# A change to a kernel

A Trainium2 kernel in Tile for eight cores. Each change is traced through the code before it is run; then its result is given, and at the end why.

## The inputs

From the reference program:

~~~python
kernel_name = 'mk_conv_preact_d2_conv_nchw512_r4_cc65c7'
~~~

The reference program's inputs, by name, type and shape, before any split over the cores:

~~~text
x: bfloat16 [32, 128, 16, 16]
L0_conv_grid1: bfloat16 [128, 12]
L0_conv_base_w1: bfloat16 [16, 128]
L0_conv_spline_w1: bfloat16 [16, 128, 8]
L0_conv_scaler1: bfloat16 [16, 128]
L0_conv_grid2: bfloat16 [16, 12]
L0_conv_base_w2: bfloat16 [128, 16]
L0_conv_spline_w2: bfloat16 [128, 16, 8]
L0_conv_scaler2: bfloat16 [128, 16]
L1_conv_w_pw1: bfloat16 [256, 128]
L1_conv_w_pw2: bfloat16 [128, 256]
L1_conv_star_scale: bfloat16 [1]
L1_conv_star_bias: bfloat16 [1]
L1_conv_rw_fc1_w: bfloat16 [64, 128, 1, 1]
L1_conv_rw_fc1_b: bfloat16 [64]
L1_conv_rw_conv_w: bfloat16 [64, 64, 1, 1]
L1_conv_rw_conv_b: bfloat16 [64]
L1_conv_rw_fc2_w: bfloat16 [1024, 64, 1, 1]
L1_conv_rw_fc2_b: bfloat16 [1024]
L1_conv_sp_fc1_w: bfloat16 [64, 128, 3, 3]
L1_conv_sp_fc1_b: bfloat16 [64]
L1_conv_sp_fc2_w: bfloat16 [1024, 64, 3, 3]
L1_conv_sp_fc2_b: bfloat16 [1024]
L1_conv_complex_weights: bfloat16 [16, 9, 4, 2]
L1_conv_spatial_weights: bfloat16 [16, 16, 4]
~~~

## The kernel

This version passes the check below.

~~~python
import contextlib
import ml_dtypes
import numpy as np
import concourse.bass as bass
from concourse import mybir
from concourse.libnrt import PhysicalAddress, get_dma_mask_from_physical, logical_to_physical_core_id
BF = mybir.dt.bfloat16
F32 = mybir.dt.float32
ALU = mybir.AluOpType
ACTF = mybir.ActivationFunctionType
AX = mybir.AxisListType
ALL = [list(range(8))]
FMAX = 3.3895313892515355e38
def input_shard_spec():
    eight = ("core_a", "core_b", "hbm")
    return {
        "x": (eight, None, None, None),
        "L1_conv_sp_fc2_w": (eight, None, None, None),
        "L1_conv_rw_fc2_w": (eight, None, None, None),
    }
def _consts():
    j = np.arange(144)
    jh, jw = j // 9, j % 9
    p = np.arange(256)
    ph, pw = p // 16, p % 16
    th = 2 * np.pi * (np.outer(jh, ph) + np.outer(jw, pw)) / 16
    C, S = np.cos(th), np.sin(th)
    mu = np.where((jw == 0) | (jw == 8), 1.0, 2.0)[:, None] / 256.0
    ident = np.eye(128)
    cs = np.zeros((128, 3, 256))
    cs[:, 0], cs[:, 1] = C[:128], S[:128]
    cs[0:16, 2], cs[16:32, 2] = C[128:], S[128:]
    even = (jh % 2 == 0).astype(np.float64)
    tail = np.zeros(128)
    tail[0:16] = tail[16:32] = even[128:]
    rows = np.stack([even[:128], even[:128], tail], axis=1)[:, :, None]
    cs = np.concatenate([cs[:, :, :128] * rows, cs[:, :, :128] * (1 - rows)], axis=2)
    ident = ident.astype(ml_dtypes.bfloat16)
    cs = cs.reshape(128, 768).astype(ml_dtypes.bfloat16)
    xy = np.zeros((128, 3, 2, 256))
    xy[:, 0, 0], xy[:, 0, 1] = (mu * C)[:128], (-mu * S)[:128]
    xy[:, 1, 0], xy[:, 1, 1] = (mu * S)[:128], (mu * C)[:128]
    xy[0:16, 2, 0], xy[0:16, 2, 1] = (mu * C)[128:], (-mu * S)[128:]
    xy[16:32, 2, 0], xy[16:32, 2, 1] = (mu * S)[128:], (mu * C)[128:]
    xyc = np.ascontiguousarray(
        xy[:, :, :, :128].reshape(128, 6, 8, 16).transpose(2, 0, 1, 3).reshape(1024, 96)
    ).astype(np.float32)
    grp = np.kron(np.eye(32), np.ones((4, 4))) / 4.0
    k = np.arange(128) % 32
    mask = np.stack([(k < 4), (k >= 4) & (k < 8)], axis=1).astype(np.float64)
    own = np.kron(np.eye(4), np.ones((32, 1)))
    cf = np.concatenate([grp, mask, own], axis=1).astype(np.float32)
    return ident, cs, cf, xyc
def kernel(tc, ins, outs):
    nc = tc.nc
    V, A, P, T, SY = nc.vector, nc.scalar, nc.gpsimd, nc.tensor, nc.sync
    out = outs[0][:, :, :, :]
    x = ins["x"][:, :, :, :]
    def g(n):
        h = ins[n]
        return h[tuple(slice(None) for _ in h.shape)]
    id_np, cs_np, cf_np, xy_np = _consts()
    id_d = nc.inline_tensor(id_np, name="kid")
    cs_d = nc.inline_tensor(cs_np, name="kcs")
    cf_d = nc.inline_tensor(cf_np, name="kcf")
    xy_d = nc.inline_tensor(xy_np, name="kxy")
    with contextlib.ExitStack() as stack:
        sb = stack.enter_context(tc.sbuf_pool(name="sb", bufs=1))
        ps = stack.enter_context(tc.psum_pool(name="ps", bufs=1))
        A.preload_act_table_set("natural_log_exp_and_others")
        def st(shape, dt, name):
            return sb.tile(shape, dt, name=name)
        def pt(shape, dt, tag, bufs):
            return ps.tile(shape, dt, name=tag, tag=tag, bufs=bufs)
        everyW = st([128, 8, 640], BF, "everyW")
        everyK = st([128, 8, 128], BF, "everyK")
        eo = st([128, 4, 8, 256], BF, "eo")
        cc = stack.enter_context(tc.collective(replica_groups=ALL, shared_outs=[everyW[:], everyK[:], eo[:]], sems=6))
        wz = st([128, 256], BF, "wz")
        V.memset(wz[:], 0.0)
        ET = mybir.EngineType
        xt = st([128, 4, 256], BF, "xt")
        xr = x.rearrange("b c h w -> c b (h w)")
        SY.dma_start(out=xt[:, 0:2], in_=xr[:, 0:2])
        SY.dma_start(out=xt[:, 2:4], in_=xr[:, 2:4])
        gr1 = st([128, 12], BF, "gr1")
        SY.dma_start(out=gr1[:], in_=g("L0_conv_grid1"))
        cf = st([128, 134], F32, "cf")
        SY.dma_start(out=cf[:], in_=cf_d[:, :])
        gr2 = st([16, 12], BF, "gr2")
        SY.dma_start(out=gr2[:], in_=g("L0_conv_grid2"))
        ident_t = st([128, 128], BF, "ident")
        SY.dma_start(out=ident_t[:], in_=id_d[:, :])
        ident = ident_t[:]
        sb1 = st([16, 2, 128], BF, "sb1")
        SY.dma_start(out=sb1[:, 0], in_=g("L0_conv_scaler1"))
        SY.dma_start(out=sb1[:, 1], in_=g("L0_conv_base_w1"))
        spl1 = st([16, 128, 8], BF, "spl1")
        SY.dma_start(out=spl1[:], in_=g("L0_conv_spline_w1"))
        spw2 = st([128, 576], BF, "spw2")
        SY.dma_start(out=spw2[:], in_=g("L1_conv_sp_fc2_w").rearrange("o i h w -> o (i h w)"))
        spl2 = st([128, 16, 8], BF, "spl2")
        SY.dma_start(out=spl2[:], in_=g("L0_conv_spline_w2"))
        sb2 = st([128, 2, 16], BF, "sb2")
        SY.dma_start(out=sb2[:, 0], in_=g("L0_conv_scaler2"))
        SY.dma_start(out=sb2[:, 1], in_=g("L0_conv_base_w2"))
        rwf2 = st([128, 64], BF, "rwf2")
        SY.dma_start(out=rwf2[:], in_=g("L1_conv_rw_fc2_w").rearrange("o i h w -> o (i h w)"))
        xy = st([128, 3, 2, 16], F32, "xy")
        pid = A.partition_id()
        A.dma_start(out=xy[:].rearrange("p t a b -> p (t a b)"), in_=xy_d[bass.ds(pid * 128, 128), :])
        cw = st([128, 3, 4, 2], BF, "cw")
        V.memset(cw[:], 0.0)
        cwr = g("L1_conv_complex_weights").rearrange("h w f r -> (h w) f r")
        P.dma_start(out=cw[:, 0:2], in_=cwr[0:128].unsqueeze(1).to_broadcast([128, 2, 4, 2]))
        P.dma_start(out=cw[0:16, 2], in_=cwr[128:144])
        P.dma_start(out=cw[16:32, 2], in_=cwr[128:144])
        star = st([128, 2], BF, "star")
        P.dma_start(out=star[:, 0:1], in_=g("L1_conv_star_scale").unsqueeze(0).to_broadcast([128, 1]))
        P.dma_start(out=star[:, 1:2], in_=g("L1_conv_star_bias").unsqueeze(0).to_broadcast([128, 1]))
        cs = st([128, 768], BF, "cs")
        SY.dma_start(out=cs[:], in_=cs_d[:, :])
        spw1 = st([64, 128, 9], BF, "spw1")
        SY.dma_start(out=spw1[:], in_=g("L1_conv_sp_fc1_w").rearrange("o i h w -> o i (h w)"))
        rw1 = st([64, 128], BF, "rw1")
        SY.dma_start(out=rw1[:], in_=g("L1_conv_rw_fc1_w").rearrange("o i h w -> o (i h w)"))
        swr = st([128, 2, 4], BF, "swr")
        SY.dma_start(out=swr[:], in_=g("L1_conv_spatial_weights").rearrange("h w f -> (h w) f").rearrange("(t p) f -> p t f", p=128))
        w1r = st([128, 2, 128], BF, "w1r")
        SY.dma_start(out=w1r[:], in_=g("L1_conv_w_pw1").rearrange("(t p) c -> p t c", p=128))
        w2raw = st([128, 256], BF, "w2raw")
        SY.dma_start(out=w2raw[:], in_=g("L1_conv_w_pw2"))
        bias = st([64, 3], BF, "bias")
        for k, nm in enumerate(("L1_conv_sp_fc1_b", "L1_conv_rw_fc1_b", "L1_conv_rw_conv_b")):
            SY.dma_start(out=bias[:, k:k + 1], in_=g(nm).unsqueeze(1))
        rwc = st([64, 64], BF, "rwc")
        SY.dma_start(out=rwc[:], in_=g("L1_conv_rw_conv_w").rearrange("o i h w -> o (i h w)"))
        b2r = st([16, 128], BF, "b2r")
        SY.dma_start(out=b2r[0:8], in_=g("L1_conv_sp_fc2_b").rearrange("(r c) -> r c", r=8))
        SY.dma_start(out=b2r[8:16], in_=g("L1_conv_rw_fc2_b").rearrange("(r c) -> r c", r=8))
        feat = st([128, 5, 4], BF, "feat")
        V.memset(feat[:], 0.0)
        rfeat = st([128, 4], BF, "rfeat")
        V.memset(rfeat[:], 0.0)
        ra1 = st([128, 3, 11], F32, "ra1")
        V.memset(ra1[:], 1.0)
        ra2 = st([16, 3, 11], F32, "ra2")
        V.memset(ra2[:], 1.0)
        srt = st([128, 4, 32], BF, "srt")
        V.memset(srt[:], 0.0)
        rwcT = st([128, 128], BF, "rwcT")
        V.memset(rwcT[:], 0.0)
        swrep = st([128, 2, 4, 32], BF, "swrep")
        V.memset(swrep[:], 0.0)
        ypad = st([128, 4, 18, 18], BF, "ypad")
        V.memset(ypad[:], 0.0)
        def group_finish(pm, name):
            vv = st([128, 4], F32, name + "vv")
            gm = st([128, 4], F32, name + "gm")
            V.tensor_copy(gm[:], pm)
            V.scalar_tensor_tensor(vv[:], gm[:], -1.0, pm, ALU.mult, ALU.mult)
            return gm, vv
        def group_rstd(vv, pv, name):
            V.scalar_tensor_tensor(vv[:], vv[:], 1e-5, pv, ALU.add, ALU.add)
            rstd = st([128, 4], F32, name + "rs")
            A.activation(rstd[:], vv[:], ACTF.Ln)
            A.activation(rstd[:], rstd[:], ACTF.Exp, scale=-0.5)
            return rstd
        def grid_diffs(gr, ra):
            for k in (1, 2, 3):
                V.tensor_tensor(ra[:, k - 1, 0:12 - k], gr[:, k:12], gr[:, 0:12 - k], ALU.subtract)
        def silu_parallel(src, n, name):
            e = st([n, 4], F32, name + "e")
            A.activation(e[:], src, ACTF.Exp, scale=-1.0)
            A.activation(e[:], e[:], ACTF.Ln, bias=1.0)
            A.activation(e[:], e[:], ACTF.Exp, scale=-1.0)
            o = st([n, 4], BF, name + "o")
            P.tensor_tensor(o[:], src, e[:], ALU.mult)
            return o
        def bsplines(src, n, gr, ra, name):
            xb = src.unsqueeze(2).to_broadcast([n, 4, 12])
            gb = gr[:].unsqueeze(1).to_broadcast([n, 4, 12])
            d = st([n, 4, 12], F32, name + "d")
            V.tensor_tensor(d[:], xb, gb, ALU.subtract)
            c = st([n, 4, 12], F32, name + "c")
            V.tensor_tensor(c[:], xb, gb, ALU.is_ge)
            rv = st([n, 2, 3, 4, 11], F32, name + "rv")
            V.tensor_tensor(
                rv[:, 0],
                d[:, :, 0:11].unsqueeze(1).to_broadcast([n, 3, 4, 11]),
                ra[:].unsqueeze(2).to_broadcast([n, 3, 4, 11]),
                ALU.mult,
            )
            bb = st([n, 4, 11], F32, name + "b0")
            V.tensor_tensor(bb[:], c[:, :, 0:11], c[:, :, 1:12], ALU.is_gt)
            V.tensor_scalar(rv[:, 1, :, :, 0:10], rv[:, 0, :, :, 1:11], -1.0, 1.0, ALU.mult, ALU.add)
            for k in (1, 2, 3):
                m = 11 - k
                tw = st([n, 2, 4, m], F32, name + f"t{k}")
                ba = bb[:]
                pair = bass.AP(tensor=ba.tensor, offset=ba.offset, ap=[ba.ap[0], [1, 2], [m + 1, 4], [1, m]])
                V.tensor_tensor(tw[:], rv[:, :, k - 1, :, 0:m], pair, ALU.mult)
                bb = st([n, 4, m], BF if k == 3 else F32, name + f"b{k}")
                V.tensor_tensor(bb[:], tw[:, 0], tw[:, 1], ALU.add)
            return bb
        def sigmoid(src, n, name):
            e = st([n, 4], F32, name)
            A.activation(e[:], src, ACTF.Exp, scale=-1.0)
            V.tensor_scalar(e[:], e[:], 1.0, None, ALU.add)
            V.reciprocal(e[:], e[:])
            return e
        def small():
            return pt([128, 512], F32, "sm", 2)
        def warm(full, n, cols=256):
            for _ in range(n):
                T.matmul(full[:, 256:256 + cols], wz[:, 0:128], wz[:, 0:cols], start=True, stop=True, skip_group_check=True)
        w9 = spw2[:].rearrange("o (i h w) -> o i h w", h=3, w=3)
        lows = [[(a, b) for a in range(3) for b in range(3)], [(2, b) for b in range(3)], [(0, b) for b in range(3)], [(2, 2)], [(2, 0)]]
        highs = [None, [(a, 2) for a in range(3)], [(a, 0) for a in range(3)], [(0, 2)], [(0, 0)]]
        mineW = st([128, 640], BF, "mineW")
        mineK = st([128, 128], BF, "mineK")
        order = stack.enter_context(contextlib.ExitStack())
        order.enter_context(tc.manual_schedule(engines={ET.PE, ET.DVE, ET.Activation, ET.Pool}))
        dr = st([128, 3, 4, 16], BF, "dr")
        d1 = st([128, 3, 4, 16], F32, "d1")
        d2 = st([128, 3, 4, 16], F32, "d2")
        for a, dd in ((0, d1), (1, d2)):
            P.tensor_tensor(
                dd[:], xy[:, :, a].unsqueeze(2).to_broadcast([128, 3, 4, 16]),
                cw[:, :, :, a].unsqueeze(3).to_broadcast([128, 3, 4, 16]), ALU.mult)
        P.tensor_tensor(dr[:], d1[:], d2[:], ALU.add)
        P.tensor_tensor(spl2[:], spl2[:], sb2[:, 0].unsqueeze(2).to_broadcast([128, 16, 8]), ALU.mult)
        bst = st([128, 4, 6], F32, "bst")
        mv = st([128, 4, 3], F32, "mv")
        junk = st([128, 256], BF, "junk")
        A.activation(junk[:], xt[:, 0], ACTF.Copy, scale=1.0 / 256.0, accum_out=mv[:, 0, 0:1])
        A.activation(junk[:], xt[:, 0], ACTF.Square, scale=1.0 / 16.0, accum_out=mv[:, 0, 2:3])
        for b in range(1, 4):
            V.bn_stats(out=bst[:, b], in_=xt[:, b])
        for b in range(1, 4):
            V.bn_aggr(out=mv[:, b, 0:2], in_=bst[:, b])
        mean, var = mv[:, :, 0], mv[:, :, 1]
        sq = st([128, 4], F32, "sq")
        V.tensor_tensor(sq[:], mean, mean, ALU.mult)
        V.tensor_tensor(mv[:, 1:4, 2], sq[:, 1:4], mv[:, 1:4, 1], ALU.add)
        V.tensor_tensor(mv[:, 0:1, 1], mv[:, 0:1, 2], sq[:, 0:1], ALU.subtract)
        pgf = small()
        warm(pgf, 18)
        pg = pgf[:, 0:8].rearrange("p (b k) -> p b k", k=2)
        T.matmul(pg, cf[:, 0:128], mv[:, :, 0::2], start=True, stop=True)
        grid_diffs(gr1, ra1)
        V.reciprocal(ra1[:], ra1[:])
        tp = pt([128, 10, 16], BF, "tp", 2)
        for k in range(2):
            T.transpose(tp[:, 8 + k], sb1[:, k], ident[0:16, 0:16])
        for k in range(8):
            T.transpose(tp[:, k], spl1[:, :, k], ident[0:16, 0:16])
        phf = small()
        warm(phf, 4)
        gm1, vv1 = group_finish(pg[:, :, 0], "n1")
        dm = st([128, 4], F32, "dm")
        V.tensor_tensor(dm[:], mean, gm1[:], ALU.subtract)
        rs1 = group_rstd(vv1, pg[:, :, 1], "n1")
        scb1 = st([128, 2, 16], BF, "scb1")
        A.copy(scb1[:], tp[:, 8:10])
        dmc = st([128, 4], F32, "dmc")
        V.tensor_scalar(dmc[:], dm[:], FMAX / 512, -FMAX / 512, ALU.min, ALU.max)
        w = st([128, 4], F32, "w")
        V.tensor_tensor(w[:], dm[:], dm[:], ALU.mult)
        V.tensor_tensor(w[:], w[:], var, ALU.add)
        s0 = st([128, 4], F32, "s0")
        V.tensor_tensor(s0[:], dmc[:], rs1[:], ALU.mult)
        si1 = silu_parallel(s0[:], 128, "si1")
        pw0 = pt([128, 128], F32, "big", 4)
        pw1_ = pt([128, 4, 128], F32, "big", 4)
        def prep(ks):
            for k in ks:
                dst = pw0[:] if k == 0 else pw1_[:, k - 1]
                nl = len(lows[k])
                for n in range(nl):
                    a, b = lows[k][n]
                    T.matmul(dst[0:64], w9[:, :, a, b], ident, start=(n == 0), stop=(n == nl - 1), skip_group_check=True)
                    if k > 0:
                        a, b = highs[k][n]
                        T.matmul(dst[64:128], w9[:, :, a, b], ident, start=(n == 0), stop=(n == nl - 1), skip_group_check=True)
        prep((1, 2, 3, 4))
        sw1 = st([128, 8, 16], BF, "sw1")
        bs1 = bsplines(s0[:], 128, gr1, ra1, "k1")
        V.tensor_tensor(sw1[:], tp[:, 0:8], scb1[:, 0].unsqueeze(1).to_broadcast([128, 8, 16]), ALU.mult)
        grid_diffs(gr2, ra2)
        V.reciprocal(ra2[:], ra2[:])
        A.copy(mineW[:, 128:384], pw1_[:, 0:2].rearrange("p a b -> p (a b)"))
        A.copy(mineW[:, 384:640], pw1_[:, 2:4].rearrange("p a b -> p (a b)"))
        sw2 = st([16, 9, 128], BF, "sw2")
        warm(phf, 6)
        ph = phf[0:16, 0:4]
        T.matmul(ph, scb1[:, 1], si1[:], start=True, stop=False)
        for k in range(8):
            T.matmul(ph, sw1[:, k], bs1[:, :, k], start=False, stop=(k == 7))
        tpa = pt([16, 8, 128], BF, "big", 4)
        for k in range(8):
            T.transpose(tpa[:, k], spl2[:, :, k], ident)
        tpb = pt([16, 128], BF, "big", 4)
        T.transpose(tpb[:], sb2[:, 1], ident)
        prep((0,))
        T.matmul(pw0[64:128], rwf2[:], ident, start=True, stop=True, skip_group_check=True)
        sg1 = sigmoid(ph, 16, "sg1")
        s2 = st([16, 4], F32, "s2")
        V.tensor_tensor(s2[:], ph, sg1[:], ALU.mult)
        A.copy(sw2[:, 0:4], tpa[:, 0:4])
        A.copy(sw2[:, 4:8], tpa[:, 4:8])
        A.copy(sw2[:, 8], tpb[:])
        pk = pt([128, 2, 64], F32, "tp", 2)
        for m in range(2):
            for t in range(3):
                n = 32 if t == 2 else 128
                c0 = t * 256 + m * 128
                T.matmul(pk[:, m], cs[0:n, c0:c0 + 128], dr[0:n, t].rearrange("p a b -> p (a b)"), start=(t == 0), stop=(t == 2))
        si2 = silu_parallel(s2[:], 16, "si2")
        A.copy(mineK[:], pk[:].rearrange("p a b -> p (a b)"))
        A.copy(mineW[:, 0:128], pw0[:])
        pzf = small()
        inc = cc.remote_dma_broadcast_einops(everyK[:], mineK[:], remote_sem=cc.sems[5], repeat="R p f -> S p R f")
        cc.wait_inc(cc.sems[5], inc, acquire=[everyK[:]])
        bs2 = bsplines(s2[:], 16, gr2, ra2, "k2")
        pz = pzf[:, 0:4]
        warm(pzf, 2)
        T.matmul(pz, sw2[:, 8], si2[:], start=True, stop=False)
        pg2f = small()
        warm(pg2f, 2)
        for k in range(8):
            T.matmul(pz, sw2[:, k], bs2[:, :, k], start=False, stop=(k == 7))
        ge = sigmoid(pz, 128, "ge")
        wc = st([128, 10, 64], BF, "wc")
        tp = pt([128, 10, 64], BF, "tp", 2)
        for t in range(9):
            T.transpose(tp[:, t], spw1[:, :, t], ident[0:64, 0:64])
        T.transpose(tp[:, 9], rw1[:], ident[0:64, 0:64])
        A.copy(wc[:, 0:5], tp[:, 0:5])
        A.copy(wc[:, 5:10], tp[:, 5:10])
        w1T = st([128, 2, 128], BF, "w1T")
        tp2 = pt([128, 4, 128], BF, "tp", 2)
        for t in range(2):
            T.transpose(tp2[:, t], w1r[:, t], ident)
        for t in range(2):
            T.transpose(tp2[:, 2 + t], w2raw[:, t * 128:(t + 1) * 128], ident)
        A.copy(w1T[:], tp2[:, 0:2])
        w2T = st([128, 2, 128], BF, "w2T")
        A.copy(w2T[:], tp2[:, 2:4])
        warm(pg2f, 8)
        q = st([128, 4], F32, "q")
        V.tensor_tensor(q[:], ge[:], rs1[:], ALU.mult)
        uv = st([128, 2, 4], F32, "uv")
        v1 = st([128, 4], F32, "v1")
        V.scalar_tensor_tensor(v1[:], q[:], 1.0, w[:], ALU.add, ALU.mult)
        V.scalar_tensor_tensor(uv[:, 0], q[:], 1.0, dm[:], ALU.add, ALU.mult)
        V.scalar_tensor_tensor(uv[:, 1], q[:], 1.0, v1[:], ALU.add, ALU.mult)
        Ac = st([128, 4], F32, "Ac")
        V.tensor_scalar(Ac[:], q[:], 1.0, None, ALU.add)
        pg2 = pg2f[:, 0:8].rearrange("p (a b) -> p a b", b=4)
        T.matmul(pg2f[:, 0:8], cf[:, 0:128], uv[:].rearrange("p a b -> p (a b)"), start=True, stop=True)
        tp4 = pt([128, 2, 128], BF, "big", 4)
        T.transpose(tp4[:, 0, 0:16], b2r[:], ident[0:16, 0:16])
        T.transpose(tp4[0:64, 1, 0:64], rwc[:], ident[0:64, 0:64])
        T.transpose(tp4[64:128, 1, 0:64], rwc[:], ident[0:64, 0:64])
        tp3 = pt([128, 2, 128], BF, "big", 4)
        for t in range(2):
            P.tensor_copy(
                swrep[:, t, :, 0:8].rearrange("p b (k f) -> p b k f", f=4),
                swr[:, t].unsqueeze(1).unsqueeze(1).to_broadcast([128, 4, 2, 4]))
            T.transpose(tp3[:, t], swrep[:, t].rearrange("p a b -> p (a b)"), ident)
        inc = cc.remote_dma_broadcast_einops(everyW[:], mineW[:], remote_sem=cc.sems[4], repeat="R p f -> S p R f")
        cc.wait_inc(cc.sems[4], inc, acquire=[everyW[:]])
        plrf = small()
        warm(plrf, 8)
        Bc = st([128, 4], F32, "Bc")
        V.scalar_tensor_tensor(Bc[:], gm1[:], -1.0, q[:], ALU.mult, ALU.mult)
        Am = st([128, 4], F32, "Am")
        V.tensor_tensor(Am[:], Ac[:], gm1[:], ALU.mult)
        x1 = st([128, 4, 256], F32, "x1")
        P.tensor_scalar(x1[:, 0], xt[:, 0], Ac[:, 0:1], Bc[:, 0:1], ALU.mult, ALU.add)
        P.tensor_scalar(x1[:, 1], xt[:, 1], Ac[:, 1:2], Bc[:, 1:2], ALU.mult, ALU.add)
        biasf = st([128, 3], F32, "biasf")
        for h in (slice(0, 64), slice(64, 128)):
            P.tensor_copy(biasf[h], bias[:])
        P.tensor_scalar(x1[:, 2], xt[:, 2], Ac[:, 2:3], Bc[:, 2:3], ALU.mult, ALU.add)
        starf = st([128, 2], F32, "starf")
        P.tensor_copy(starf[:], star[:])
        P.tensor_scalar(x1[:, 3], xt[:, 3], Ac[:, 3:4], Bc[:, 3:4], ALU.mult, ALU.add)
        b2T = st([128, 16], F32, "b2T")
        A.copy(b2T[:], tp4[:, 0, 0:16])
        for h in (slice(0, 64), slice(64, 128)):
            A.copy(rwcT[h, h], tp4[h, 1, 0:64])
        gm2, vv2 = group_finish(pg2[:, 0], "n2")
        rs2 = group_rstd(vv2, pg2[:, 1], "n2")
        V.tensor_tensor(Am[:], Am[:], gm2[:], ALU.add)
        ysc = st([128, 4], F32, "ysc")
        ybi = st([128, 4], F32, "ybi")
        V.tensor_tensor(ysc[:], Ac[:], rs2[:], ALU.mult)
        V.scalar_tensor_tensor(ybi[:], Am[:], -1.0, rs2[:], ALU.mult, ALU.mult)
        w2f = st([128, 2, 128, 4], BF, "w2f")
        P.tensor_copy(w2f[:], w2T[:].unsqueeze(3).to_broadcast([128, 2, 128, 4]))
        A.activation(
            ypad[:, 1, 1:17, 1:17], xt[:, 1].rearrange("p (h w) -> p h w", h=16), ACTF.Identity,
            bias=ybi[:, 1:2], scale=ysc[:, 1:2])
        for b in (0, 2, 3):
            V.tensor_scalar(
                ypad[:, b, 1:17, 1:17], xt[:, b].rearrange("p (h w) -> p h w", h=16),
                ysc[:, b:b + 1], ybi[:, b:b + 1], ALU.mult, ALU.add,
            )
        swb = st([128, 2, 256], BF, "swb")
        for t in range(2):
            A.activation(swb[:, t], tp3[:].rearrange("p a b -> p (a b)"), ACTF.Copy, scale=cf[:, 128 + t:129 + t])
        s1 = st([128, 2, 16, 16], BF, "s1")
        r1 = st([128, 2, 256], BF, "r1")
        r2 = st([128, 2, 256], BF, "r2")
        xp = st([128, 2, 4, 256], BF, "xp")
        tt_ = st([128, 2, 4, 256], BF, "ttmp")
        Tacc = st([128, 2], F32, "Tacc")
        Racc = st([128, 2], F32, "Racc")
        w2r = st([128, 4, 2, 128, 4], BF, "w2r")
        gs_ = st([128, 4, 2, 512], BF, "gs")
        sw_ = st([128, 4, 512], BF, "swm")
        z = st([128, 4, 2, 256], BF, "z")
        o = st([128, 4, 256], BF, "o")
        srT = st([128, 128], BF, "srT")
        swb4 = st([128, 4, 512], BF, "swb4")
        kview = everyK[:].rearrange("p r (m f c) -> p m f r c", m=2, f=4)
        outr = out.rearrange("(r b) c h w -> b c r (h w)", b=4)
        def fc1(p):
            pf = pt([128, 256], F32, "tp", 2)
            for par in range(2):
                T.matmul(pf[64 * par:64 * par + 64], wc[:, 9], ypad[:, 2 * p + par, 1:17, 1:17], start=True, stop=True, skip_group_check=True)
            V.tensor_scalar(r1[:, p], pf[:], biasf[:, 1:2], 0.0, ALU.add, ALU.max)
        def taps(pc, p, ts):
            for t in ts:
                dy, dx = t // 3, t % 3
                for par in range(2):
                    T.matmul(pc[64 * par:64 * par + 64], wc[:, t], ypad[:, 2 * p + par, dy:dy + 16, dx:dx + 16],
                             start=(t == 0), stop=(t == 8), skip_group_check=True)
        def rwconv(p):
            pr = pt([128, 256], F32, "tp", 2)
            for par in range(2):
                h = slice(64 * par, 64 * par + 64)
                T.matmul(pr[h], rwcT[:, h], r1[:, p], start=True, stop=True, skip_group_check=True)
            A.activation(r2[:, p], pr[:], ACTF.Relu, bias=biasf[:, 2:3], accum_out=Racc[:, p:p + 1])
        def s1relu(pc, p):
            A.activation(
                s1[:, p].rearrange("p h w -> p (h w)"), pc[:], ACTF.Relu,
                bias=biasf[:, 0:1], accum_out=Tacc[:, p:p + 1])
        def flat(t, m, p):
            return t[:, m, 2 * p:2 * p + 2].rearrange("p a b -> p (a b)")
        def pw1(p, m):
            pp = pt([128, 512], F32, "big", 4)
            T.matmul(pp[:], w1T[:, m], ypad[:, 2 * p:2 * p + 2, 1:17, 1:17], start=True, stop=True)
            return pp
        def xp_square(p, m):
            tv = flat(tt_, m, p)
            V.tensor_tensor(tv, tv, tv, ALU.mult)
        def xp_affine(p, m):
            P.tensor_scalar(flat(xp, m, p), flat(tt_, m, p), starf[:, 0:1], starf[:, 1:2], ALU.mult, ALU.add)
        def xp_square1(b, m):
            V.tensor_tensor(tt_[:, m, b], tt_[:, m, b], tt_[:, m, b], ALU.mult)
        def xp_affine1(b, m):
            P.tensor_scalar(xp[:, m, b], tt_[:, m, b], starf[:, 0:1], starf[:, 1:2], ALU.mult, ALU.add)
        def xp_affine0(m):
            V.tensor_scalar(xp[:, m, 0], tt_[:, m, 0], starf[:, 0:1], starf[:, 1:2], ALU.mult, ALU.add)
        def feat_dst(q, par, p, lo, hi):
            return feat[64 * q:64 * q + 64, lo:hi, 2 * p + par]
        def feat_rows(par, p):
            h = slice(64 * par, 64 * par + 64)
            with nc.allow_low_precision(reason="bf16 features"):
                V.tensor_reduce(feat_dst(0, par, p, 1, 3), s1[h, p, 0::15, :], AX.X, ALU.add, negate=True)
        def feat_cols(par, p):
            h = slice(64 * par, 64 * par + 64)
            with nc.allow_low_precision(reason="bf16 features"):
                V.tensor_reduce(feat_dst(1, par, p, 1, 3), s1[h, p, :, 0::15].rearrange("i h w -> i w h"), AX.X, ALU.add, negate=True)
        def feat_small(par, p, copy):
            h = slice(64 * par, 64 * par + 64)
            copy(feat_dst(0, par, p, 3, 5), s1[h, p, 0, 0::15])
            copy(feat_dst(1, par, p, 3, 5), s1[h, p, 15, 0::15])
            copy(feat_dst(0, par, p, 0, 1), Tacc[h, p:p + 1])
        def logits(pl, bcol, name):
            lg = st([128, 4, 8], F32, name + "lg")
            V.scalar_tensor_tensor(
                lg[:].rearrange("p f k -> p (f k)").rearrange("p (r b) -> p r b", b=4),
                pl, 1.0 / 256.0, b2T[:, bcol:bcol + 8].unsqueeze(2).to_broadcast([128, 8, 4]), ALU.mult, ALU.add)
            return lg
        def maximum(lg, name):
            mx = st([128, 8], F32, name + "mx")
            V.tensor_reduce(mx[:], lg[:].rearrange("p f k -> p k f"), AX.X, ALU.max)
            return mx
        def exps(lg, mx):
            V.tensor_tensor(lg[:], lg[:], mx[:].unsqueeze(1).to_broadcast([128, 4, 8]), ALU.subtract)
            fl = lg[:].rearrange("p f k -> p (f k)")
            A.activation(fl, fl, ACTF.Exp)
        def sums(lg, name, between=None):
            sm = st([128, 8], F32, name + "sm")
            V.tensor_reduce(sm[:], lg[:].rearrange("p f k -> p k f"), AX.X, ALU.add)
            if between:
                between()
            V.reciprocal(sm[:], sm[:])
            return sm
        def scale_w2(b, t0=0, t1=2, eng=V):
            eng.tensor_tensor(
                w2r[:, b, t0:t1], w2f[:, t0:t1],
                rr[:, t0:t1, b].unsqueeze(2).to_broadcast([128, t1 - t0, 128, 4]), ALU.mult)
        xs = st([128, 4, 2, 2, 128], BF, "xs")
        def fold(b, eng, ts=slice(0, 2)):
            lo, hi = xp[:, ts, b, 0:128], xp[:, ts, b, 128:256]
            eng.tensor_tensor(xs[:, b, ts, 0], lo, hi, ALU.add)
            eng.tensor_tensor(xs[:, b, ts, 1], lo, hi, ALU.subtract)
        def foldp(b, t, m):
            V.tensor_tensor(xs[:, b, t, m], xp[:, t, b, 0:128], xp[:, t, b, 128:256], ALU.subtract if m else ALU.add)
        held = {}
        def gstage(b, ms=(0, 1)):
            for m in ms:
                held[b, m] = pt([128, 512], F32, "big", 4)
                for t in range(2):
                    T.matmul(
                        held[b, m][:].rearrange("p (f d) -> p f d", f=4), xs[:, b, t, m],
                        w2r[:, b, t].rearrange("p d f -> p f d"), start=(t == 0), stop=(t == 1))
        def ghalf(b, t):
            for m in range(2):
                if t == 0:
                    held[b, m] = pt([128, 512], F32, "big", 4)
                T.matmul(
                    held[b, m][:].rearrange("p (f d) -> p f d", f=4), xs[:, b, t, m],
                    w2r[:, b, t].rearrange("p d f -> p f d"), start=(t == 0), stop=(t == 1))
        def gpart(b, t, m):
            T.matmul(
                held[b, m][:].rearrange("p (f d) -> p f d", f=4), xs[:, b, t, m],
                w2r[:, b, t].rearrange("p d f -> p f d"), start=(t == 0), stop=(t == 1))
        def gevac(b):
            for m in range(2):
                A.copy(gs_[:, b, m], held[b, m][:])
        def swstage(b, evac=False):
            pw = pt([128, 512], F32, "big", 4)
            T.matmul(pw[:], srT[:], swb4[:, b], start=True, stop=True)
            if evac:
                A.copy(sw_[:, b], pw[:])
            return pw
        def zstage_direct(b, pw):
            V.tensor_tensor(z[:, b], pw[:].rearrange("p (t q) -> p t q", t=2), xp[:, :, b], ALU.mult)
        def zstage(b, eng=V):
            eng.tensor_tensor(z[:, b], sw_[:, b].rearrange("p (t q) -> p t q", t=2), xp[:, :, b], ALU.mult)
        held_z, held_k = {}, {}
        def z_tile(b):
            if b not in held_z:
                held_z[b] = pt([128, 512], F32, "sm", 2)
            return held_z[b]
        def ke_tile(b):
            if b not in held_k:
                held_k[b] = pt([128, 128], F32, "tp", 2)
            return held_k[b]
        def odd(b):
            return ke_tile(b)[:] if b == 3 else z_tile(b)[:, 256:384]
        def keven(b):
            for f in range(4):
                T.matmul(
                    ke_tile(b)[:].rearrange("p (r c) -> p r c", r=8), gs_[:, b, 0, f * 128:(f + 1) * 128], kview[:, 0, f],
                    start=(f == 0), stop=(f == 3), skip_group_check=True)
        def kodd(b):
            for f in range(4):
                T.matmul(
                    odd(b).rearrange("p (r c) -> p r c", r=8), gs_[:, b, 1, f * 128:(f + 1) * 128], kview[:, 1, f],
                    start=(f == 0), stop=(f == 3), skip_group_check=True)
        def zmix(b, last=True):
            for t in range(2):
                T.matmul(z_tile(b)[:, 0:256], w2T[:, t], z[:, b, t], start=(t == 0), stop=last and t == 1, skip_group_check=True)
        def zkstage(b):
            zmix(b, False)
            for f in range(4):
                T.matmul(
                    z_tile(b)[:, 0:256].rearrange("p (h r c) -> p h r c", h=2, r=8), gs_[:, b, 0, f * 128:(f + 1) * 128],
                    kview[:, 0, f].unsqueeze(1).to_broadcast([128, 2, 8, 16]), start=False, stop=(f == 3), skip_group_check=True)
            kodd(b)
        x1v = x1[:].rearrange("p b (h q) -> p b h q", h=2)
        def add_even(b):
            V.tensor_tensor(x1v[:, b], x1v[:, b], ke_tile(b)[:].unsqueeze(1).to_broadcast([128, 2, 128]), ALU.add)
        def add_z(b):
            V.tensor_tensor(x1[:, b], x1[:, b], z_tile(b)[:, 0:256], ALU.add)
        def add_odd(b):
            V.tensor_tensor(o[:, b, 0:128], x1v[:, b, 0], odd(b), ALU.add)
            V.tensor_tensor(o[:, b, 128:256], x1v[:, b, 1], odd(b), ALU.subtract)
        fc1(0)
        pc0 = pt([128, 256], F32, "big", 4)
        taps(pc0, 0, range(3))
        fc1(1)
        taps(pc0, 0, range(3, 6))
        rwconv(0)
        taps(pc0, 0, range(6, 9))
        rwconv(1)
        for b in range(4):
            V.tensor_scalar(swb4[:, b], swb[:].rearrange("p a b -> p (a b)"), cf[:, 130 + b:131 + b], None, ALU.mult)
        pc1 = pt([128, 256], F32, "big", 4)
        taps(pc1, 1, range(9))
        s1relu(pc0, 0)
        for par in range(2):
            h = slice(64 * par, 64 * par + 64)
            V.tensor_copy(rfeat[64:128].rearrange("i (p r) -> i r p", r=2)[:, par], Racc[h])
        plr = plrf[:, 0:32].rearrange("p (r b) -> p r b", b=4)
        for r in range(8):
            T.matmul(plr[:, r], everyW[:, r, 0:128], rfeat[:], start=True, stop=True)
        pp00 = pw1(0, 0)
        pp01 = pw1(0, 1)
        pp10 = pw1(1, 0)
        feat_rows(0, 0)
        feat_rows(1, 0)
        lgr = logits(plr, 8, "r")
        feat_cols(0, 0)
        feat_cols(1, 0)
        mxr = maximum(lgr, "r")
        s1relu(pc1, 1)
        pp11 = pw1(1, 1)
        feat_small(0, 0, P.tensor_copy)
        feat_small(1, 0, P.tensor_copy)
        feat_small(0, 1, P.tensor_copy)
        feat_small(1, 1, A.copy)
        feat_rows(0, 1)
        exps(lgr, mxr)
        feat_rows(1, 1)
        feat_cols(0, 1)
        feat_cols(1, 1)
        A.activation(flat(tt_, 0, 0), pp00[:], ACTF.Relu)
        smr = sums(lgr, "r")
        rr = st([128, 2, 4, 4], BF, "rr")
        V.tensor_tensor(
            rr[:].rearrange("p t b f -> p (t b) f"), lgr[:].rearrange("p f k -> p k f"),
            smr[:].unsqueeze(2).to_broadcast([128, 8, 4]), ALU.mult)
        A.activation(flat(tt_, 1, 0), pp01[:], ACTF.Relu)
        A.activation(flat(tt_, 1, 0), flat(tt_, 1, 0), ACTF.Square)
        plsf = small()
        warm(plsf, 1)
        pls = plsf[:, 0:32].rearrange("p (r b) -> p r b", b=4)
        for r in range(8):
            for k in range(5):
                T.matmul(pls[:, r], everyW[:, r, k * 128:(k + 1) * 128], feat[:, k], start=(k == 0), stop=(k == 4))
        dum = small()
        warm(dum, 6)
        scale_w2(0, 1, 2, P)
        scale_w2(1, 0, 1, P)
        scale_w2(2, 0, 1, P)
        xp_square(0, 0)
        for m in range(2):
            A.activation(xp[:, m, 1], tt_[:, m, 1], ACTF.Identity, bias=starf[:, 1:2], scale=starf[:, 0:1])
        A.activation(flat(tt_, 0, 1), pp10[:], ACTF.Relu)
        scale_w2(0, 0, 1)
        xp_affine0(0)
        lgs = logits(pls, 0, "s")
        xp_affine0(1)
        mxs = maximum(lgs, "s")
        foldp(0, 0, 0)
        exps(lgs, mxs)
        foldp(0, 0, 1)
        foldp(0, 1, 0)
        foldp(0, 1, 1)
        gstage(0)
        A.activation(flat(tt_, 1, 1), pp11[:], ACTF.Relu)
        for m in range(2):
            tv = flat(tt_, m, 1)
            if m:
                gevac(0)
            A.activation(tv, tv, ACTF.Square)
            xp_affine(1, m)
        scale_w2(3, eng=P)
        sms = sums(lgs, "s", lambda: foldp(1, 0, 0))
        foldp(1, 0, 1)
        V.tensor_tensor(
            srt[:, :, 0:8].rearrange("p b (t f) -> p t b f", f=4),
            lgs[:].rearrange("p f (t b) -> p t b f", b=4),
            sms[:].rearrange("p (t b) -> p t b", b=4).unsqueeze(3).to_broadcast([128, 2, 4, 4]), ALU.mult)
        foldp(1, 1, 0)
        foldp(1, 1, 1)
        tp = pt([128, 128], BF, "sm", 2)
        T.transpose(tp[:], srt[:].rearrange("p b k -> p (b k)"), ident)
        V.tensor_copy(srT[:], tp[:])
        scale_w2(1, 1, 2)
        ghalf(1, 0)
        pw = swstage(0)
        ghalf(1, 1)
        gevac(1)
        zstage_direct(0, pw)
        keven(0)
        add_even(0)
        kodd(0)
        foldp(2, 0, 0)
        zmix(0)
        foldp(2, 0, 1)
        swstage(1, True)
        add_z(0)
        foldp(2, 1, 0)
        add_odd(0)
        foldp(2, 1, 1)
        ghalf(2, 0)
        zstage(1)
        scale_w2(2, 1, 2)
        keven(1)
        add_even(1)
        kodd(1)
        swstage(2, True)
        foldp(3, 0, 0)
        zmix(1)
        add_z(1)
        foldp(3, 0, 1)
        ghalf(2, 1)
        gevac(2)
        swstage(3, True)
        add_odd(1)
        foldp(3, 1, 0)
        foldp(3, 1, 1)
        zstage(2)
        ghalf(3, 0)
        keven(2)
        add_even(2)
        zstage(3)
        kodd(2)
        zmix(2)
        gpart(3, 1, 0)
        gpart(3, 1, 1)
        gevac(3)
        add_z(2)
        add_odd(2)
        zkstage(3)
        add_z(3)
        add_odd(3)
        order.close()
        for arm in tc.SwitchCoreId([ET.Pool, ET.SP], n=256):
            rank = arm.logical % 8
            phys = [logical_to_physical_core_id((arm.logical - rank + r) % 128, node_id_4=arm.node_id_4) for r in range(8)]
            pa = PhysicalAddress.from_phys(phys[0], node_id=arm.node_id_4)
            masks = [get_dma_mask_from_physical(p, phys[0]) for p in phys]
            arrivals = sum(bin(m).count("1") for m in masks[1:])
            for b in range(4):
                if rank:
                    cc.remote_dma(
                        eo[:, b, rank], o[:, b], remote_sem=cc.sems[b],
                        pid=pa.pnc, routing_id=pa.rid, dma_engine_mask=masks[rank])
                else:
                    SY.dma_start(out=outr[b][:, 0], in_=o[:, b])
                    cc.wait_inc(cc.sems[b], arrivals, acquire=[eo[:, b]])
                    SY.dma_start(out=outr[b][:, 1:8], in_=eo[:, b, 1:8])
~~~

## The check

Each version is built for the chip and then run in the instruction-level simulator with its race detector on. The run must end, and the outputs must be finite and agree with the reference within bounds. A version can fail by a data race, a semaphore race, a deadlock, NaN or inf, wrong values, a read of memory that it has not written, or a refusal by the build. The simulator fills memory that was never written with NaN and refuses most reads of bytes that still belong to an earlier tile. Tile gives a tile its slot at its first write; tiles of one tag take their slots in the order in which the code first writes them, while other ready work may be reordered; a deadlock over slots is found when the kernel is built. The race detector takes semaphore waits and drains, with what follows from them, as order. Queue order serves between TensorE's matmuls and transposes, except in the row-tile case below; on another engine it does not order a compute instruction's write after an earlier compute instruction's read, whatever the distance. It also counts as data races, when nothing orders them, two engines on one PSUM bank and 32-partition quadrant, reads included; two matmuls from different row tiles of one tiling mode into one bank and quadrant; and two Pool instructions in which different Q7 cores both read or both write the same 16 partitions, the cores being counted from each operand's start partition. A wait on an engine's compute instruction covers its earlier compute instructions. Most reads of SBUF or PSUM bytes last written under another tensor's name are refused, padding included.

## Change 1, to the kernel above

~~~diff
--- before.py
+++ after.py
@@ -386,11 +386,16 @@
         P.tensor_scalar(x1[:, 2], xt[:, 2], Ac[:, 2:3], Bc[:, 2:3], ALU.mult, ALU.add)
         starf = st([128, 2], F32, "starf")
         P.tensor_copy(starf[:], star[:])
+        sg = st([128, 2], F32, "sg")
+        P.tensor_tensor(sg[:, 1:2], starf[:, 0:1], starf[:, 0:1], ALU.mult)
+        P.tensor_scalar(sg[:, 1:2], sg[:, 1:2], 1e-30, 2e-15, ALU.is_lt, ALU.mult)
+        P.tensor_tensor(sg[:, 0:1], starf[:, 0:1], sg[:, 1:2], ALU.add)
         P.tensor_scalar(x1[:, 3], xt[:, 3], Ac[:, 3:4], Bc[:, 3:4], ALU.mult, ALU.add)
         b2T = st([128, 16], F32, "b2T")
         A.copy(b2T[:], tp4[:, 0, 0:16])
         for h in (slice(0, 64), slice(64, 128)):
             A.copy(rwcT[h, h], tp4[h, 1, 0:64])
+        bq = st([128, 2], F32, "bq")
         gm2, vv2 = group_finish(pg2[:, 0], "n2")
         rs2 = group_rstd(vv2, pg2[:, 1], "n2")
         V.tensor_tensor(Am[:], Am[:], gm2[:], ALU.add)
@@ -408,6 +413,9 @@
                 ypad[:, b, 1:17, 1:17], xt[:, b].rearrange("p (h w) -> p h w", h=16),
                 ysc[:, b:b + 1], ybi[:, b:b + 1], ALU.mult, ALU.add,
             )
+        V.reciprocal(sg[:, 1:2], sg[:, 0:1])
+        P.tensor_tensor(bq[:, 0:1], starf[:, 1:2], sg[:, 1:2], ALU.mult)
+        P.tensor_tensor(bq[:, 1:2], bq[:, 0:1], bq[:, 0:1], ALU.add)
         swb = st([128, 2, 256], BF, "swb")
         for t in range(2):
             A.activation(swb[:, t], tp3[:].rearrange("p a b -> p (a b)"), ACTF.Copy, scale=cf[:, 128 + t:129 + t])
@@ -457,14 +465,8 @@
         def xp_square(p, m):
             tv = flat(tt_, m, p)
             V.tensor_tensor(tv, tv, tv, ALU.mult)
-        def xp_affine(p, m):
-            P.tensor_scalar(flat(xp, m, p), flat(tt_, m, p), starf[:, 0:1], starf[:, 1:2], ALU.mult, ALU.add)
-        def xp_square1(b, m):
-            V.tensor_tensor(tt_[:, m, b], tt_[:, m, b], tt_[:, m, b], ALU.mult)
-        def xp_affine1(b, m):
-            P.tensor_scalar(xp[:, m, b], tt_[:, m, b], starf[:, 0:1], starf[:, 1:2], ALU.mult, ALU.add)
-        def xp_affine0(m):
-            V.tensor_scalar(xp[:, m, 0], tt_[:, m, 0], starf[:, 0:1], starf[:, 1:2], ALU.mult, ALU.add)
+        def shift(p, m):
+            P.tensor_scalar(flat(xp, m, p), flat(tt_, m, p), bq[:, 0:1], None, ALU.add)
         def feat_dst(q, par, p, lo, hi):
             return feat[64 * q:64 * q + 64, lo:hi, 2 * p + par]
         def feat_rows(par, p):
@@ -511,7 +513,12 @@
             eng.tensor_tensor(xs[:, b, ts, 0], lo, hi, ALU.add)
             eng.tensor_tensor(xs[:, b, ts, 1], lo, hi, ALU.subtract)
         def foldp(b, t, m):
-            V.tensor_tensor(xs[:, b, t, m], xp[:, t, b, 0:128], xp[:, t, b, 128:256], ALU.subtract if m else ALU.add)
+            src = tt_ if b < 2 else xp
+            lo, hi = src[:, t, b, 0:128], src[:, t, b, 128:256]
+            if b < 2 and m == 0:
+                V.scalar_tensor_tensor(xs[:, b, t, 0], lo, bq[:, 1:2], hi, ALU.add, ALU.add)
+            else:
+                V.tensor_tensor(xs[:, b, t, m], lo, hi, ALU.subtract if m else ALU.add)
         held = {}
         def gstage(b, ms=(0, 1)):
             for m in ms:
@@ -541,7 +548,7 @@
                 A.copy(sw_[:, b], pw[:])
             return pw
         def zstage_direct(b, pw):
-            V.tensor_tensor(z[:, b], pw[:].rearrange("p (t q) -> p t q", t=2), xp[:, :, b], ALU.mult)
+            V.scalar_tensor_tensor(z[:, b], tt_[:, :, b], bq[:, 0:1], pw[:].rearrange("p (t q) -> p t q", t=2), ALU.add, ALU.mult)
         def zstage(b, eng=V):
             eng.tensor_tensor(z[:, b], sw_[:, b].rearrange("p (t q) -> p t q", t=2), xp[:, :, b], ALU.mult)
         held_z, held_k = {}, {}
@@ -625,9 +632,9 @@
         A.activation(flat(tt_, 0, 0), pp00[:], ACTF.Relu)
         smr = sums(lgr, "r")
         rr = st([128, 2, 4, 4], BF, "rr")
-        V.tensor_tensor(
-            rr[:].rearrange("p t b f -> p (t b) f"), lgr[:].rearrange("p f k -> p k f"),
-            smr[:].unsqueeze(2).to_broadcast([128, 8, 4]), ALU.mult)
+        V.scalar_tensor_tensor(
+            rr[:].rearrange("p t b f -> p (t b) f"), lgr[:].rearrange("p f k -> p k f"), sg[:, 0:1],
+            smr[:].unsqueeze(2).to_broadcast([128, 8, 4]), ALU.mult, ALU.mult)
         A.activation(flat(tt_, 1, 0), pp01[:], ACTF.Relu)
         A.activation(flat(tt_, 1, 0), flat(tt_, 1, 0), ACTF.Square)
         plsf = small()
@@ -641,69 +648,65 @@
         scale_w2(0, 1, 2, P)
         scale_w2(1, 0, 1, P)
         scale_w2(2, 0, 1, P)
+        A.activation(flat(tt_, 0, 1), pp10[:], ACTF.Relu)
         xp_square(0, 0)
-        for m in range(2):
-            A.activation(xp[:, m, 1], tt_[:, m, 1], ACTF.Identity, bias=starf[:, 1:2], scale=starf[:, 0:1])
-        A.activation(flat(tt_, 0, 1), pp10[:], ACTF.Relu)
         scale_w2(0, 0, 1)
-        xp_affine0(0)
+        foldp(0, 0, 0)
         lgs = logits(pls, 0, "s")
-        xp_affine0(1)
+        foldp(0, 0, 1)
         mxs = maximum(lgs, "s")
-        foldp(0, 0, 0)
+        foldp(0, 1, 0)
         exps(lgs, mxs)
-        foldp(0, 0, 1)
-        foldp(0, 1, 0)
         foldp(0, 1, 1)
+        foldp(1, 0, 0)
         gstage(0)
         A.activation(flat(tt_, 1, 1), pp11[:], ACTF.Relu)
+        gevac(0)
         for m in range(2):
             tv = flat(tt_, m, 1)
-            if m:
-                gevac(0)
             A.activation(tv, tv, ACTF.Square)
-            xp_affine(1, m)
-        scale_w2(3, eng=P)
-        sms = sums(lgs, "s", lambda: foldp(1, 0, 0))
-        foldp(1, 0, 1)
-        V.tensor_tensor(
+            shift(1, m)
+        scale_w2(2, 1, 2, P)
+        scale_w2(3, 0, 1, P)
+        scale_w2(3, 1, 2, P)
+        sms = sums(lgs, "s", lambda: foldp(1, 0, 1))
+        foldp(1, 1, 0)
+        V.scalar_tensor_tensor(
             srt[:, :, 0:8].rearrange("p b (t f) -> p t b f", f=4),
-            lgs[:].rearrange("p f (t b) -> p t b f", b=4),
-            sms[:].rearrange("p (t b) -> p t b", b=4).unsqueeze(3).to_broadcast([128, 2, 4, 4]), ALU.mult)
-        foldp(1, 1, 0)
+            lgs[:].rearrange("p f (t b) -> p t b f", b=4), sg[:, 0:1],
+            sms[:].rearrange("p (t b) -> p t b", b=4).unsqueeze(3).to_broadcast([128, 2, 4, 4]), ALU.mult, ALU.mult)
         foldp(1, 1, 1)
         tp = pt([128, 128], BF, "sm", 2)
         T.transpose(tp[:], srt[:].rearrange("p b k -> p (b k)"), ident)
         V.tensor_copy(srT[:], tp[:])
         scale_w2(1, 1, 2)
         ghalf(1, 0)
-        pw = swstage(0)
+        pw0s = swstage(0)
         ghalf(1, 1)
         gevac(1)
-        zstage_direct(0, pw)
+        zstage_direct(0, pw0s)
         keven(0)
         add_even(0)
         kodd(0)
         foldp(2, 0, 0)
+        foldp(2, 0, 1)
         zmix(0)
-        foldp(2, 0, 1)
-        swstage(1, True)
+        pw1s = swstage(1)
         add_z(0)
         foldp(2, 1, 0)
         add_odd(0)
         foldp(2, 1, 1)
         ghalf(2, 0)
-        zstage(1)
-        scale_w2(2, 1, 2)
+        zstage_direct(1, pw1s)
         keven(1)
         add_even(1)
         kodd(1)
         swstage(2, True)
         foldp(3, 0, 0)
+        ghalf(2, 1)
         zmix(1)
         add_z(1)
         foldp(3, 0, 1)
-        ghalf(2, 1)
         gevac(2)
         swstage(3, True)
         add_odd(1)
~~~

### Trace

1. The hunks, in diff order.
   - Pool hunk: new `sg` [128,2] F32. Three Pool instructions write `sg[:, 1:2]` twice and then `sg[:, 0:1]`. `bq` [128,2] F32 is declared.
   - After `ypad`: DVE `reciprocal` over `sg[:, 1:2]`, then Pool writes `bq[:, 0:1]` and `bq[:, 1:2]`.
   - Helpers: the `xp_affine*` functions go, and `shift(p, m)` writes `xp` from `tt_` plus `bq0`.
   - `foldp` reads `tt_` for b<2. `zstage_direct` reads `tt_`, `bq0` and a PSUM tile.
   - `rr` and `srt` become `scalar_tensor_tensor` with scalar `sg[:, 0:1]`.
   - Tail order: the ACT affine for b=1 goes, `gevac(0)` moves, `scale_w2(2,1,2)` goes to Pool, `scale_w2(3)` is split, `swstage(1)` stays in PSUM (tag "big"), and `zmix(1)` follows `ghalf(2, 1)`.

2. Algebra. The old value is xp = s·t + b, with s and b in `starf`. `sg1` = (s·s < 1e-30)·2e-15 and `sg0` = s + `sg1`. After the reciprocal `sg1` = 1/`sg0`, so `bq0` = b/`sg0` and `bq1` = 2·`bq0`. Then `sg0`·(t + `bq0`) equals the old xp. At s=0, `sg0` is 2e-15 and `bq0` is 5e14·b, finite in F32 and bf16; multiplying back gives b. If s·s < 1e-30 then |s| < 1e-15, so the sum is at least 1e-15 and never zero. No inf arises.

3. Does each product get the factor once? The G path uses `xs` · `w2r`, with `w2r` = `w2f`·`rr` and `rr` carrying `sg0`: once. The spatial path is `srT`·`swb4` times (t+bq), with `srt` carrying `sg0`: once. Even fold: `lo + bq[:, 1:2] + hi` = (lo+bq0)+(hi+bq0). The odd fold cancels `bq0`. For b=2,3, `xp` already holds t+bq0 and plain folds are used. The factor closes for all four b. Relative bf16 rounding of t+bq is like that of s·t+b.

4. Who writes `tt_` squared before the reads? m=0, b=0,1: ACT Relu, then `xp_square(0, 0)` on DVE over both b, before `foldp(0, 0, 0)`. m=1: ACT Relu then Square in place. m=0,1 for b=2,3: Relu, then Square in the loop, then `shift(1, m)`, whose `flat(xp, m, 1)` is `xp[:, m, 2:4]`. Remaining readers of `xp` are `foldp(2/3)` and `zstage(2/3)`. `xp[:, :, 0:2]` is never written, but `zstage(1)` has become `zstage_direct(1, pw1s)`, and no printed call reads it. No unwritten read.

5. Order on `sg`. Pool reads `sg[:, 1:2]` for `sg0`, then DVE overwrites it reading `sg0`. That is cross-engine RAW and WAR on one tile, for which waits are generated. Pool then reads `sg[:, 1:2]` for `bq0`, waiting on DVE. The in-place Pool instruction starts at partition 0 with 128 partitions, so each Q7 core handles its own 16. `rr` and `srt` read only `sg0`, which is not overwritten.

6. Are the new Pool neighbours a Q7 hazard? `bq` writes start at partition 0. The later `feat_small` copies write `feat[64:128]`, where cores are counted from 64. In the kernel before, `w2f` stood in that neighbour position, also writing all 128 partitions, with no data chain to `feat_small`. That kernel has no race, so an order between such pairs comes from the dependency layer and does not depend on which tile is in front. The `bq` pair is of the same kind.

7. Operand legality. `zstage_direct`: in0 `tt_[:, :, b]` is [128,2,256] SBUF, the scalar is F32 [128,1], and in1 is PSUM [128,2,256]. That is one PSUM tensor, which the Trainium skill's PSUM page permits. In `foldp` all inputs start at partition 0, so there is no quadrant mismatch. `rr`: output [128,8,4], in0 [128,8,4], in1 broadcast [128,8,4]: two free dims, as in `logits`.

8. `srt`: the output [128,2,4,4] has steps 4, 32, 1, which do not merge, so there are three free dims. Can this instruction carry three? Every other `scalar_tensor_tensor` here has at most two. The Trainium skill's scalar-operand page names three 3-D patterns for the plain two-tensor form and gives no count for this form. The plain form does carry three free dims in `bsplines`. No printed line refuses it, and it remains an open risk.

9. PSUM tag "big", 4 slots, in first-write order after the fc stage: pp00, pp01, pp10, pp11, held00, held01, held10, held11, pw0s, pw1s, held20, held21, sw2, sw3, held30, held31.
   - held00 and held01 need the Relus of pp00 and pp01, both earlier on ACT.
   - held10 needs the pp10 Relu, now earlier. held11 needs the pp11 Relu, before `gevac(0)`.
   - pw0s and pw1s need `gevac(0)`, which waits only for `gstage(0)`.
   - held20 and held21 find slots at the latest when `gevac(1)` frees held10 and held11, and its ACT position precedes any wait on them.

10. The crucial slots. sw2 needs pw0s freed by `zstage_direct(0, pw0s)`, which DVE reaches after `srT`. sw3 finds a slot at the latest when `zstage_direct(1, pw1s)` frees pw1s. DVE reaches that after `add_z(0)` (needs `zmix(0)`, earlier on PE) and `foldp(2,1,1)` (needs `shift`). PE issues `swstage(1)` after `zmix(0)`, and neither waits for sw3. held30 and held31 find slots at the latest when `gevac(2)` frees held20 and held21, and it needs `ghalf(2, 1)` and, ahead of it on ACT, the sw2 copy. No cycle.

11. Is there a cycle through the ACT order? ACT runs: Relu pp10, exps(lgs), Relu pp11, `gevac(0)`, Squares. `gevac(0)` needs `foldp(0,*)` and `scale_w2(0,*)`; the DVE part needs exps input and earlier `tt_`. `sums` waits on exps only. DVE `foldp(2,..)` needs `shift`, needs Square, needs `gevac(0)`, needs `gstage(0)`, and all are upstream. Pool: `shift` precedes `scale_w2(2, 1, 2, P)`, which `ghalf(2, 1)` awaits. This closes.

12. "sm" order stays plsf, dum, tp, z0, z1, z2, z3. z1 first writes at `kodd(1)`, after tp was read by the `srT` copy. z2 waits for `add_odd(0)`. "tp" holds ke0, ke1, ke2, ke3, with `add_even` freeing the first three and `add_odd(3)` the last. In z1, `zmix(1)` clears bits of a bank whose columns 256:384 are finished; the PSUM page states that only bits clear, so the odd data survives. Moving `zmix(1)` behind `ghalf(2, 1)` changes another bank only.

13. Late waits. `swstage(2, True)` evacuates on ACT before `gevac(2)`. PE `ghalf(2, 1)` does not await the sw2 copy, and sw2's slot needs no copy that ACT issues later, so ACT is never blocked by its own later copy. Remote sends and `eo` semaphores are untouched. SBUF growth is 16 bytes of payload.

14. Weighing. Values, slots, first writes and orders close. The riskiest new access is `zstage_direct(1, pw1s)`, a PSUM tile held while four "big" tiles are live; it closes because `swstage(3, True)` is written after its DVE reader can run. The residual fault would be a build refusal of the three-free-dim `srt` instruction. The forecast is a pass.

Verdict before the run: it passes the check (chance of passing: 75 in 100).

### Result

The version was refused by the build.

~~~text
AssertionError: scalar_tensor_tensor: out lowers to [[128, 128], [4, 2], [32, 4], [1, 4]], which has 3 free dimensions of more than one element; the compiler back end takes at most two besides the partition dimension (contiguous dimensions merge: slice or rearrange the operand so that they do, or issue one scalar_tensor_tensor per outer index) (the compiler back end: "ScalarTensorTensor instruction requires 2D or 3D inputs")
~~~

## Trying a fix

Step 8 found it, and step 14 kept it as the residual risk: the refused output [4, 2], [32, 4], [1, 4] is the `srt` view over t, b, f, against a limit of two free dimensions. One instruction per t drops the outer index and keeps `sg[:, 0:1]` applied once.

~~~diff
--- before.py
+++ after.py
@@ -672,8 +672,9 @@
         sms = sums(lgs, "s", lambda: foldp(1, 0, 1))
         foldp(1, 1, 0)
-        V.scalar_tensor_tensor(
-            srt[:, :, 0:8].rearrange("p b (t f) -> p t b f", f=4),
-            lgs[:].rearrange("p f (t b) -> p t b f", b=4), sg[:, 0:1],
-            sms[:].rearrange("p (t b) -> p t b", b=4).unsqueeze(3).to_broadcast([128, 2, 4, 4]), ALU.mult, ALU.mult)
+        for t in range(2):
+            V.scalar_tensor_tensor(
+                srt[:, :, 4 * t:4 * t + 4],
+                lgs[:, :, 4 * t:4 * t + 4].rearrange("p f b -> p b f"), sg[:, 0:1],
+                sms[:, 4 * t:4 * t + 4].unsqueeze(2).to_broadcast([128, 4, 4]), ALU.mult, ALU.mult)
         foldp(1, 1, 1)
         tp = pt([128, 128], BF, "sm", 2)
~~~

Each half writes [128, 4, 4] with steps 32 and 1, reads `lgs` with steps 1 and 8, and broadcasts `sms`, so no operand exceeds two free dimensions. Together the halves cover columns 0:8 once, before the transpose. The other new calls, in `foldp`, `zstage_direct` and `rr`, have at most two. No tile or slot is added. What remains is a slot cycle or race that the build refusal hid; the traced order shows none. Chance of passing: 85 in 100.

The patched version passed the check.

The run confirms that two instructions over t build, and that the values, slots and order of the rest of change 1 pass; the patched version was not run on a chip. The patch cures the fault for the check and undoes no part of the change. It gives up only the single instruction: DVE issues two for `srt`. The printed code shows no other `scalar_tensor_tensor` above two free dimensions.

## Why change 1 failed

The limit comes from the message alone: a `scalar_tensor_tensor` operand may keep at most two free dimensions of more than one element, counted after contiguous ones merge. In the `srt` view no neighbouring pair merges: t is placed outside b, and its step 4 is not the 4 · 32 that b spans, while b's step 32 is not the 4 that f spans. Before the change the same views stood in a plain `V.tensor_tensor`, which the build accepts with three free dimensions; that form protected these lines. Folding in `sg[:, 0:1]` changed the form and with it the limit.

On a chip. The build refuses this version, so no program exists and nothing reaches a chip.

The trace in hindsight. Step 8 went wrong. It counted three free dimensions correctly and saw that every other `scalar_tensor_tensor` has at most two, then left it as "an open risk"; step 14 forecast a pass over it. Its comparison with `bsplines` concerns the plain two-tensor form and says nothing about the form with a scalar. The printed code gave a hint: `logits` and `foldp` keep this instruction to one or two free dimensions, while the products with three in `bsplines` use `tensor_tensor`.

Steps 9 and 10 hold in their outcome, that no slot cycle arises: with four slots, pw0s and pw1s follow held00 and held01, which `gevac(0)` frees, and pw0s and pw1s are freed before sw2 and sw3 are first written, since `zmix(0)` and `zmix(1)` stand ahead on PE. Step 6 closed the Q7 question by analogy with the passing kernel and traced no wait for the new pair; its conclusion is not contradicted, since the patched version keeps those `bq` writes and passes.

To carry over. When a `tensor_tensor` is rewritten as `scalar_tensor_tensor` to fold in a per-partition factor, write out the lowered step and count of each operand, merge what merges, and compare the free dimensions with the two that this instruction takes.
